# A change to a kernel

A Trainium2 kernel in Tile for eight cores. Each change is traced through the code before it is run; then its result is given, and at the end why.

## The inputs

From the reference program:

~~~python
kernel_name = 'mk_seq_postln_d1_jaxref_r8_f17f9a'
~~~

The reference program's inputs, by name, type and shape, before any split over the cores:

~~~text
L0_attn_x: bfloat16 [1, 1024, 512]
L0_attn_wq: bfloat16 [512, 4096]
L0_attn_wk: bfloat16 [512, 1024]
L0_attn_wv: bfloat16 [512, 1024]
L0_attn_wo: bfloat16 [4096, 512]
L0_ffn_ln_w: bfloat16 [512]
L0_ffn_gate_w: bfloat16 [1792, 512]
L0_ffn_up_w: bfloat16 [1792, 512]
L0_ffn_down_w: bfloat16 [512, 1792]
~~~

## The kernel

This version passes the check below.

~~~python
import numpy as np
import ml_dtypes
import concourse.bass as bass
from concourse import mybir
BF = mybir.dt.bfloat16
F32 = mybir.dt.float32
ALU = mybir.AluOpType
ACTF = mybir.ActivationFunctionType
ET = mybir.EngineType
T, HID, HD, NH = 1024, 512, 128, 4
GROUPS = [list(range(8))]
IT = 112
RMS_EPS = 1e-5
LN_EPS = 1e-5
SCALE = float(1.0 / np.sqrt(HD))
T0 = (5, 0)
NT = (3, 5)
M = (48, 80)
def input_shard_spec():
    c = ("core_a", "core_b", "hbm")
    return {
        "L0_attn_wq": (None, c),
        "L0_attn_wk": (None, c),
        "L0_attn_wv": (None, c),
        "L0_attn_wo": (c, None),
        "L0_ffn_gate_w": (c, None),
        "L0_ffn_up_w": (c, None),
        "L0_ffn_down_w": (None, c),
    }
def _rope_tables():
    THETA, FACTOR, HI_FF, LO_FF, ORIG_MAX = (500000.0, 8.0, 4.0, 1.0, 1024)
    inv = 1.0 / THETA ** (np.arange(0, HD, 2, dtype=np.float64) / HD)
    wavelen = 2.0 * np.pi / inv
    low_wl = ORIG_MAX / LO_FF
    high_wl = ORIG_MAX / HI_FF
    smooth = (ORIG_MAX / wavelen - LO_FF) / (HI_FF - LO_FF)
    scaled = np.where(wavelen > low_wl, inv / FACTOR, inv)
    mid = (wavelen <= low_wl) & (wavelen >= high_wl)
    scaled = np.where(mid, (1 - smooth) * inv / FACTOR + smooth * inv, scaled)
    inv = scaled.astype(np.float32)
    pos = np.arange(T, dtype=np.float32)
    fr = pos[:, None] * inv[None, :]
    emb = np.concatenate([fr, fr], axis=-1)
    return np.cos(emb).T.copy(), np.sin(emb).T.copy()
def _sel():
    sel = np.zeros((128, 5, 80), np.float32)
    for p in range(128):
        for t in range(5):
            sel[p, t, 16 * t + p % 16] = 1.0
    return sel.reshape(128, 400).astype(ml_dtypes.bfloat16)
def kernel(tc, ins, outs):
    nc = tc.nc
    out = outs[0]
    x = ins["L0_attn_x"]
    cos_np, sin_np = _rope_tables()
    sin_np[64:128] *= -1.0
    tab = nc.inline_tensor(
        np.concatenate([cos_np, sin_np], axis=1).astype(ml_dtypes.bfloat16), name="ropetab"
    )
    cst = nc.inline_tensor(_sel(), name="constmats")
    with (
        tc.sbuf_pool(name="w", bufs=1) as wp,
        tc.sbuf_pool(name="pt", bufs=4) as pp,
        tc.sbuf_pool(name="tmp", bufs=2) as tp,
        tc.psum_pool(name="ps_s", bufs=2) as ps_s,
        tc.psum_pool(name="ps_o", bufs=2) as ps_o,
        tc.psum_pool(name="ps_m", bufs=2) as ps_m,
    ):
        warm = wp.tile([128, 512], BF, name="warm")
        nc.vector.memset(warm[:], 0.0)
        warm2 = wp.tile([128, 1], BF, name="warm2")
        ident_t = wp.tile([128, 128], BF, name="ident")
        ident = ident_t[:]
        mask_t = wp.tile([128, 128], BF, name="mask")
        mask = mask_t[:]
        sel = wp.tile([128, 5, 80], BF, name="sel")
        x_sb = wp.tile([128, 8, HID], BF, name="x_sb")
        wq = wp.tile([128, 4, 512], BF, name="wq")
        wk = wp.tile([128, 4, 128], BF, name="wk")
        wv = wp.tile([128, 4, 128], BF, name="wv")
        wo = wp.tile([128, 4, 512], BF, name="wo")
        tabs = wp.tile([128, 2, T], BF, name="tabs")
        gw = wp.tile([IT, 2, HID], BF, name="gw")
        uw = wp.tile([IT, 2, HID], BF, name="uw")
        dw = wp.tile([128, 4, 2 * IT], BF, name="dw")
        lnw = wp.tile([128, 4], BF, name="lnw")
        xres = [wp.tile([M[c], HID], BF, name=f"xres{c}") for c in range(2)]
        nc.gpsimd.memset(ident, 1.0)
        nc.gpsimd.affine_select(
            ident, ident, pattern=[[1, 128]], compare_op=ALU.is_equal, fill=0.0, base=0, channel_multiplier=-1
        )
        nc.gpsimd.memset(mask, 1.0)
        nc.gpsimd.affine_select(
            mask, mask, pattern=[[1, 128]], compare_op=ALU.is_ge, fill=0.0, base=0, channel_multiplier=-1
        )
        slab = wp.tile([128, 2816], BF, name="slab")
        wall = wp.tile([128, 8, 2816], BF, name="wall")
        pieces = (((0, 1), (2,)), ((0, 1, 2, 3, 4),))
        send = [[wp.tile([128, len(p), HID], BF, name=f"send{c}{i}") for i, p in enumerate(pieces[c])] for c in (0, 1)]
        recv = [[wp.tile([128, len(p), HID], BF, name=f"recv{c}{i}") for i, p in enumerate(pieces[c])] for c in (0, 1)]
        res = [wp.tile([M[c], HID], BF, name=f"res{c}") for c in range(2)]
        gat = [wp.tile([M[c], 8, HID], BF, name=f"gat{c}") for c in range(2)]
        mhalf = wp.tile([80, 1], F32, name="mhalf")
        nc.gpsimd.memset(mhalf[:], -0.5)
        v1 = wp.tile([128, 8, 129], BF, name="v1")
        nc.gpsimd.memset(v1[:, :, 128:129], 1.0)
        nc.gpsimd.memset(slab[64:128, 1792:2816], 0.0)
        xT = wp.tile([128, 4, T], BF, name="xT")
        kq = wp.tile([128, 1 + NH, T], BF, name="kq")
        aT = [wp.tile([128, NH, 128 * NT[c]], BF, name=f"aT{c}") for c in range(2)]
        with (
            tc.collective(
                replica_groups=GROUPS,
                shared_outs=[wall[:], gat[0][:], gat[1][:]] + [r[:] for rc in recv for r in rc],
                sems=6,
            ) as cc,
            tc.manual_schedule(engines={ET.PE, ET.SP}),
        ):
            xv = x[0].rearrange("(t p) h -> p t h", p=128)
            tabv = tab[:, :].rearrange("p (c t) -> p c t", c=2)
            def load_x(eng, t, n=1):
                eng.dma_start(out=x_sb[:, t : t + n, :], in_=xv[:, t : t + n, :])
            load_x(nc.sync, 0)
            load_x(nc.scalar, 1)
            load_x(nc.sync, 2)
            load_x(nc.scalar, 3)
            nc.sync.dma_start(out=wk[:], in_=ins["L0_attn_wk"].rearrange("(p k) n -> p k n", p=128))
            nc.scalar.dma_start(out=wq[:], in_=ins["L0_attn_wq"].rearrange("(p k) n -> p k n", p=128))
            nc.sync.dma_start(out=tabs[:, :, 0:512], in_=tabv[:, :, 0:512])
            load_x(nc.sync, 4, 2)
            load_x(nc.sync, 6, 2)
            nc.sync.dma_start(out=wv[:], in_=ins["L0_attn_wv"].rearrange("(p k) n -> p k n", p=128))
            nc.sync.dma_start(out=tabs[:, :, 512:1024], in_=tabv[:, :, 512:1024])
            def load_gu():
                nc.sync.dma_start(out=lnw[:], in_=ins["L0_ffn_ln_w"].rearrange("(k p) -> p k", p=128))
                nc.sync.dma_start(out=gw[:], in_=ins["L0_ffn_gate_w"].rearrange("(k p) n -> p k n", p=IT))
                nc.sync.dma_start(out=uw[:], in_=ins["L0_ffn_up_w"].rearrange("(k p) n -> p k n", p=IT))
            def load_dw():
                nc.sync.dma_start(out=dw[:], in_=ins["L0_ffn_down_w"].rearrange("(k p) n -> p k n", p=128))
            def load_rest():
                nc.sync.dma_start(out=wo[:], in_=ins["L0_attn_wo"].rearrange("(k p) n -> p k n", p=128))
                nc.sync.dma_start(out=sel[:], in_=cst[:, :].rearrange("p (t m) -> p t m", t=5))
                pid = nc.sync.partition_id()
                xr = x[0].rearrange("(m r) h -> m r h", r=8)
                for c in (1, 0):
                    nc.sync.dma_start(
                        out=xres[c][:],
                        in_=xr[16 * T0[c] : 16 * T0[c] + M[c], bass.ds(pid, 1), :].rearrange("m r h -> m (r h)"),
                    )
            nc.scalar.activation(warm2[:], warm[:, 0:1], ACTF.Exp)
            pw = ps_m.tile([128, 512], F32, name="psm")
            for _ in range(7):
                nc.tensor.matmul(pw[:], warm[:, 0:128], warm[:], start=True, stop=True)
            def xtr(t):
                pool, name = ((ps_o, "pso"), (ps_m, "psm"))[t % 2]
                pt = pool.tile([128, 4, 128], BF, name=name)
                for k in range(4):
                    nc.tensor.transpose(pt[:, k, :], x_sb[:, t, k : HID : 4], ident)
                if t % 2 == 0:
                    nc.vector.tensor_copy(xT[:, :, bass.ts(t, 128)], pt[:])
                else:
                    nc.scalar.copy(xT[:, :, bass.ts(t, 128)], pt[:])
            def proj_rope(i, half, dma=True):
                ps = ps_s.tile([128, 2, 512], F32, name="pss")
                for b in range(2):
                    ii, hf = (i + b, half) if half is not None else (i, b)
                    for k in range(4):
                        w = wk[:, k, :] if ii == 0 else wq[:, k, 128 * ii - 128 : 128 * ii]
                        nc.tensor.matmul(ps[:, b, :], w, xT[:, k, bass.ts(hf, 512)], start=k == 0, stop=k == 3)
                if half is not None:
                    dst = kq[:, i : i + 2, bass.ts(half, 512)]
                    cos, sin = (
                        tabs[:, a, bass.ts(half, 512)].unsqueeze(1).to_broadcast([128, 2, 512]) for a in range(2)
                    )
                else:
                    dst = kq[:, i, :].rearrange("p (b t) -> p b t", b=2)
                    cos, sin = (tabs[:, a, :].rearrange("p (b t) -> p b t", b=2) for a in range(2))
                raw = tp.tile([128, 2, 512], BF, name="raw")
                t1 = tp.tile([128, 2, 512], BF, name="t1")
                t2 = tp.tile([128, 2, 512], BF, name="t2")
                if dma:
                    nc.scalar.copy(raw[:], ps[:])
                    u = tp.tile([128, 2, 512], BF, name="u")
                    nc.vector.tensor_mul(u[:], raw[:], sin)
                    nc.sync.dma_start(out=t2[0:64], in_=u[64:128])
                    nc.sync.dma_start(out=t2[64:128], in_=u[0:64])
                    nc.gpsimd.tensor_mul(t1[:], raw[:], cos)
                    nc.vector.tensor_add(dst, t1[:], t2[:])
                else:
                    for b in range(2):
                        nc.scalar.copy(raw[:, b], ps[:, b])
                        nc.vector.tensor_mul(t2[0:64, b], raw[64:128, b], sin[64:128, b])
                        nc.vector.tensor_mul(t2[64:128, b], raw[0:64, b], sin[0:64, b])
                        nc.vector.tensor_mul(t1[:, b], raw[:, b], cos[:, b])
                        nc.vector.tensor_add(dst[:, b], t1[:, b], t2[:, b])
            def vproj(g):
                pv = ps_m.tile([128, 4, 128], F32, name="psm")
                for t in range(4):
                    for k in range(4):
                        nc.tensor.matmul(
                            pv[:, t, :], xT[:, k, bass.ts(4 * g + t, 128)], wv[:, k, :], start=k == 0, stop=k == 3
                        )
                nc.scalar.copy(v1[:, 4 * g : 4 * g + 4, 0:128], pv[:])
            def slab_gu(wi, wt):
                pt = ps_m.tile([128, 4, 2, IT], BF, name="psm")
                for k in range(4):
                    for i in range(2):
                        nc.tensor.transpose(pt[:, k, i, :], wt[:, i, bass.ts(k, 128)], ident[0:IT, 0:IT])
                nc.vector.tensor_mul(
                    slab[:, 896 * wi : 896 * wi + 896].rearrange("p (k i) -> p k i", k=4),
                    pt[:].rearrange("p k a b -> p k (a b)"),
                    lnw[:].unsqueeze(2).to_broadcast([128, 4, 2 * IT]),
                )
            def slab_d():
                pt = ps_m.tile([IT, 2, 512], BF, name="psm")
                for i in range(2):
                    for k in range(4):
                        nc.tensor.transpose(pt[:, i, bass.ts(k, 128)], dw[:, k, bass.ts(i, IT)], ident)
                nc.scalar.copy(slab[0:IT, 1792:2816], pt[:].rearrange("p a b -> p (a b)"))
                inc = cc.remote_dma_broadcast_einops(
                    wall[:], slab[:], remote_sem=cc.sems[0], repeat="R p c -> S p R c"
                )
                cc.wait_inc(cc.sems[0], inc, acquire=[wall[:]])
            PLAN = {
                1: (
                    ([(0, 0, 0, 0, 4), (1, 0, 1, 1, 3)], (0, 4, 2)),
                    (
                        [(0, 0, 2, 2, 2), (0, 2, 3, 3, 1), (0, 3, 0, 4, 1)]
                        + [(1, 0, 4, 4, 1), (1, 1, 1, 4, 1), (1, 2, 2, 4, 1), (1, 3, 3, 4, 1)],
                        (0, 2, 3),
                    ),
                ),
                0: (
                    ([(0, 0, 0, 5, 3), (1, 0, 1, 5, 3)], None),
                    ([(0, 0, 2, 5, 3), (1, 0, 3, 5, 3)], None),
                    ([(0, 0, 4, 5, 3), (1, 0, 5, 5, 3)], (3, 1, 1)),
                    ([(0, 0, 6, 6, 2), (0, 2, 7, 7, 1)], (0, 2, 2)),
                ),
            }
            st = {}
            def s_group(c, h, g):
                if g == 0:
                    st[c, h] = dict(P=pp.tile([128, 2816], BF, name="P"), at={}, tot=0)
                d = st[c, h]
                blocks, diag = PLAN[c][g]
                ps = ps_s.tile([128, 2, 512], F32, name="pss")
                n0 = sum(b[4] for b in blocks if b[0] == 0)
                n1 = sum(b[4] for b in blocks if b[0] == 1)
                for bank, o, j, t, n in blocks:
                    nc.tensor.matmul(
                        ps[:, bank, 128 * o : 128 * (o + n)], kq[:, 0, bass.ts(j, 128)],
                        kq[:, 1 + h, 128 * t : 128 * (t + n)], start=True, stop=True,
                    )
                    for i in range(n):
                        d["at"][j, t + i] = d["tot"] + 128 * (n0 * bank + o + i)
                dst = d["P"][:, d["tot"] : d["tot"] + 128 * (n0 + n1)]
                if n0 == n1:
                    dst, src = dst.rearrange("p (b q) -> p b q", b=2), ps[:, :, 0 : 128 * n0]
                else:
                    src = ps[:].rearrange("p a b -> p (a b)")[:, 0 : 128 * (n0 + n1)]
                nc.scalar.activation(dst, src, ACTF.Exp, scale=SCALE)
                if diag:
                    o, step, n = diag
                    o = d["tot"] + 128 * o
                    blk = d["P"][:, o : o + 128 * step * n].rearrange("p (b q) -> p b q", b=n)[:, :, 0:128]
                    nc.vector.tensor_mul(blk, blk, mask.unsqueeze(1).to_broadcast([128, n, 128]))
                d["tot"] += 128 * (n0 + n1)
            def av(c, h, ts):
                d = st[c, h]
                if "an" not in d:
                    d["an"] = pp.tile([128, 5, 128], BF, name="an")
                n, t0 = len(ts), ts[0]
                po = ps_o.tile([128, 3, 129], F32, name="pso")
                for i, ti in enumerate(ts):
                    t = T0[c] + ti
                    for j in range(t + 1):
                        o = d["at"][j, t]
                        nc.tensor.matmul(po[:, i, :], d["P"][:, o : o + 128], v1[:, j, :], start=j == 0, stop=j == t)
                rl = tp.tile([128, 3], F32, name="rl")
                nc.vector.reciprocal(rl[:, 0:n], po[:, 0:n, 128])
                nc.vector.tensor_mul(
                    d["an"][:, t0 : t0 + n, :], po[:, 0:n, 0:128], rl[:, 0:n].unsqueeze(2).to_broadcast([128, n, 128])
                )
            def tr(c, h, ts):
                pt = ps_m.tile([128, 5, 128], BF, name="psm")
                n = len(ts)
                for i, t in enumerate(ts):
                    nc.tensor.transpose(pt[:, i, :], st[c, h]["an"][:, t, :], ident)
                nc.vector.tensor_copy(
                    aT[c][:, h, 128 * ts[0] : 128 * (ts[0] + n)], pt[:, 0:n, :].rearrange("p a b -> p (a b)")
                )
            def oproj(c, t):
                po = ps_m.tile([128, 512], F32, name="psm")
                for h in range(NH):
                    nc.tensor.matmul(
                        po[:], aT[c][:, h, bass.ts(t, 128)], wo[:, h, :], start=h == 0, stop=h == NH - 1
                    )
                i = [t in p for p in pieces[c]].index(True)
                dst = send[c][i][:, t - pieces[c][i][0], :]
                if c == 0 and t == 2:
                    nc.vector.tensor_copy(dst[:, 0:256], po[:, 0:256])
                    nc.scalar.copy(dst[:, 256:512], po[:, 256:512])
                elif t % 2 == 0:
                    nc.vector.tensor_copy(dst, po[:])
                else:
                    nc.scalar.copy(dst, po[:])
                if t == pieces[c][i][-1]:
                    sem = cc.sems[1 + (2 if c == 1 else i)]
                    inc = cc.remote_dma_broadcast_einops(
                        recv[c][i][:].rearrange("p t h -> p (t h)"),
                        send[c][i][:].rearrange("p t h -> p (t h)"),
                        remote_sem=sem,
                        rearrange="R (a S) c -> S (R a) c",
                    )
                    cc.wait_inc(sem, inc, acquire=[recv[c][i][:]])
            def ln(halves, m, dsts):
                s6 = tp.tile([80, 2, 6], F32, name="s6")
                for i in range(2):
                    nc.vector.bn_stats(s6[0:m, i], halves[i])
                mv = tp.tile([80, 2], F32, name="mv")
                nc.vector.bn_aggr(mv[0:m], s6[0:m])
                for dst, rms in dsts:
                    vv = tp.tile([80, 1], F32, name=f"vv{rms}")
                    if rms:
                        nc.vector.tensor_scalar(
                            vv[0:m], mv[0:m, 1:2], 1.0 + RMS_EPS, LN_EPS * RMS_EPS, op0=ALU.mult, op1=ALU.add
                        )
                    else:
                        nc.vector.tensor_scalar_add(vv[0:m], mv[0:m, 1:2], LN_EPS)
                    rs = tp.tile([80, 1], F32, name=f"rs{rms}")
                    nc.gpsimd.tensor_tensor(rs[0:m], vv[0:m], mhalf[0:m], op=ALU.pow)
                    nb = tp.tile([80, 1], F32, name=f"nb{rms}")
                    nc.vector.scalar_tensor_tensor(
                        nb[0:m], rs[0:m], -1.0, mv[0:m, 0:1], op0=ALU.mult, op1=ALU.mult
                    )
                    nc.scalar.activation(
                        dst[:, 256:512], halves[1], ACTF.Identity, scale=rs[0:m], bias=nb[0:m]
                    )
                    nc.vector.tensor_scalar(
                        dst[:, 0:256], halves[0], mv[0:m, 0:1], rs[0:m], op0=ALU.subtract, op1=ALU.mult
                    )
            fs = [{}, {}]
            def ysum(c):
                m = M[c]
                halves = []
                for i in range(2):
                    py_t = ps_o.tile([128, 256], F32, name="pso")
                    py, cs = py_t[0:m, :], bass.ts(i, 256)
                    halves.append(py)
                    nc.tensor.matmul(py, ident[0:m, 0:m], xres[c][:, cs], start=True, stop=False)
                    for k, p in enumerate(pieces[c]):
                        for b, t in enumerate(p):
                            nc.tensor.matmul(
                                py, sel[:, t, 0:m], recv[c][k][:, b, cs], start=False, stop=t == NT[c] - 1
                            )
                nx = tp.tile([80, HID], BF, name="nx")
                z = tp.tile([80, HID], BF, name="z")
                ln(halves, m, [(nx[0:m], 1), (z[0:m], 0)])
                fs[c].update(nx=nx, z=z)
            def nxtr(c):
                m = M[c]
                pt = ps_m.tile([128, 4, 128], BF, name="psm")
                for k in range(4):
                    nc.tensor.transpose(pt[:, k, 0:m], fs[c]["nx"][0:m, bass.ts(k, 128)], ident[0:m, 0:m])
                nxT = tp.tile([128, 4, 80], BF, name="nxT")
                nc.vector.tensor_copy(nxT[:, :, 0:m], pt[:, :, 0:m])
                fs[c]["nxT"] = nxT
                fs[c]["hT"] = tp.tile([128, 16, 80], BF, name="hT")
            def gateup(c, q):
                m = M[c]
                nxT, hT = fs[c]["nxT"], fs[c]["hT"]
                if c == 1:
                    pg_t = ps_s.tile([128, 2, 512], F32, name="pss")
                    pg = pg_t[:, :, 0 : 4 * m]
                else:
                    if q % 2 == 0:
                        fs[c]["pg"] = ps_s.tile([128, 2, 512], F32, name="pss")
                    pg = fs[c]["pg"][:, q % 2, 0 : 8 * m].rearrange("p (w n) -> p w n", w=2)
                for i in range(4):
                    r, ii = (4 * q + i) // 2, i % 2
                    for w in range(2):
                        for k in range(4):
                            o = 896 * w + k * 224 + ii * IT
                            nc.tensor.matmul(
                                pg[:, w, i * m : i * m + m], wall[:, r, o : o + 128], nxT[:, k, 0:m],
                                start=k == 0, stop=k == 3,
                            )
                g, u = pg[0:IT, 0, :], pg[0:IT, 1, :]
                th = tp.tile([IT, 320], F32, name="th")
                nc.scalar.activation(th[:, 0 : 4 * m], g, ACTF.Tanh, scale=0.5)
                nc.vector.scalar_tensor_tensor(
                    th[:, 0 : 4 * m], th[:, 0 : 4 * m], 1.0, g, op0=ALU.add, op1=ALU.mult
                )
                nc.vector.scalar_tensor_tensor(
                    hT[0:IT, 4 * q : 4 * q + 4, 0:m],
                    th[:, 0 : 4 * m].rearrange("p (a b) -> p a b", a=4),
                    0.5,
                    u.rearrange("p (a b) -> p a b", a=4),
                    op0=ALU.mult, op1=ALU.mult,
                )
            def down(c, q):
                m = M[c]
                if q == 0:
                    fs[c]["pd"] = ps_m.tile([128, 4, 128], F32, name="psm")
                pd = fs[c]["pd"]
                for i in range(4 * q, 4 * q + 4):
                    for hc in range(4):
                        o = 1792 + 512 * (i % 2) + 128 * hc
                        nc.tensor.matmul(
                            pd[:, hc, 0:m], wall[0:IT, i // 2, o : o + 128], fs[c]["hT"][0:IT, i, 0:m],
                            start=i == 0 and hc == 0, stop=i == 15 and hc == 3, skip_group_check=True,
                        )
                if q == 3:
                    yT = tp.tile([128, 4, 80], BF, name="yT")
                    nc.vector.tensor_copy(yT[:, :, 0:m], pd[:, :, 0:m])
                    fs[c]["yT"] = yT
            def back(c):
                m = M[c]
                pool, name = ((ps_o, "pso"), (ps_m, "psm"))[c]
                halves = []
                for i in range(2):
                    pf_t = pool.tile([128, 256], F32, name=name)
                    pf = pf_t[0:m, :]
                    halves.append(pf)
                    nc.tensor.matmul(
                        pf, ident[0:m, 0:m], fs[c]["z"][0:m, bass.ts(i, 256)], start=True, stop=False,
                        skip_group_check=True,
                    )
                    for b in range(2):
                        nc.tensor.matmul(
                            pf[:, bass.ts(b, 128)], fs[c]["yT"][:, 2 * i + b, 0:m], ident, start=False, stop=b == 1,
                            skip_group_check=True,
                        )
                ln(halves, m, [(res[c][:], 0)])
                inc = cc.remote_dma_broadcast_einops(
                    gat[c][:], res[c][:], remote_sem=cc.sems[4 + c], repeat="R p c -> S p R c"
                )
                cc.wait_inc(cc.sems[4 + c], inc, acquire=[gat[c][:]])
                ov = out[0].rearrange("(m r) h -> m r h", r=8)
                nc.sync.dma_start(out=ov[16 * T0[c] : 16 * T0[c] + m], in_=gat[c][:])
            for t in range(4):
                xtr(t)
            proj_rope(0, 0, dma=False)
            proj_rope(2, 0, dma=False)
            load_gu()
            load_dw()
            for t in range(4, 8):
                xtr(t)
            vproj(0)
            proj_rope(4, None)
            s_group(1, 0, 0)
            load_rest()
            proj_rope(0, 1)
            s_group(1, 1, 0)
            proj_rope(2, 1)
            vproj(1)
            s_group(1, 2, 0)
            slab_gu(0, gw)
            slab_gu(1, uw)
            s_group(1, 3, 0)
            slab_d()
            av(1, 0, (0, 1))
            av(1, 1, (0, 1))
            s_group(1, 0, 1)
            av(1, 2, (0, 1))
            s_group(1, 1, 1)
            av(1, 0, (2, 3, 4))
            av(1, 3, (0, 1))
            s_group(1, 2, 1)
            av(1, 1, (2, 3, 4))
            tr(1, 0, range(5))
            s_group(1, 3, 1)
            av(1, 2, (2, 3, 4))
            tr(1, 1, range(5))
            s_group(0, 0, 0)
            av(1, 3, (2, 3, 4))
            tr(1, 2, range(5))
            s_group(0, 0, 1)
            s_group(0, 0, 2)
            tr(1, 3, range(5))
            oproj(1, 0)
            s_group(0, 0, 3)
            oproj(1, 1)
            for h in range(NH):
                for g in range(4):
                    if h < NH - 1:
                        s_group(0, h + 1, g)
                    if h == 0 and g < 3:
                        oproj(1, g + 2)
                    if g == 1 and h > 0:
                        tr(0, h - 1, range(3))
                    if h == 3 and g == 0:
                        ysum(1)
                    if g == 1:
                        av(0, h, (0, 1))
                    if g == 3:
                        av(0, h, (2,))
            tr(0, 3, (0, 1))
            nxtr(1)
            oproj(0, 0)
            oproj(0, 1)
            tr(0, 3, (2,))
            oproj(0, 2)
            for q in range(4):
                gateup(1, q)
            ysum(0)
            for q in range(4):
                down(1, q)
            back(1)
            nxtr(0)
            for q in range(4):
                gateup(0, q)
            for q in range(4):
                down(0, q)
            back(0)
~~~

## The check

Each version is built for the chip and then run in the instruction-level simulator with its race detector on. The run must end, and the outputs must be finite and agree with the reference within bounds. A version can fail by a data race, a semaphore race, a deadlock, NaN or inf, wrong values, a read of memory that it has not written, or a refusal by the build. The simulator fills memory that was never written with NaN and refuses most reads of bytes that still belong to an earlier tile. Tile gives a tile its slot at its first write; tiles of one tag take their slots in the order in which the code first writes them, while other ready work may be reordered; a deadlock over slots is found when the kernel is built. The race detector takes semaphore waits and drains, with what follows from them, as order. Queue order serves between TensorE's matmuls and transposes, except in the row-tile case below; on another engine it does not order a compute instruction's write after an earlier compute instruction's read, whatever the distance. It also counts as data races, when nothing orders them, two engines on one PSUM bank and 32-partition quadrant, reads included; two matmuls from different row tiles of one tiling mode into one bank and quadrant; and two Pool instructions in which different Q7 cores both read or both write the same 16 partitions, the cores being counted from each operand's start partition. A wait on an engine's compute instruction covers its earlier compute instructions. Most reads of SBUF or PSUM bytes last written under another tensor's name are refused, padding included.

## Change 1, to the kernel above

~~~diff
--- before.py
+++ after.py
@@ -152,21 +152,31 @@
             for _ in range(7):
                 nc.tensor.matmul(pw[:], warm[:, 0:128], warm[:], start=True, stop=True)
             def xtr(t):
-                pool, name = ((ps_o, "pso"), (ps_m, "psm"))[t % 2]
+                pool, name = ((ps_s, "pss"), (ps_m, "psm"), (ps_s, "pss"), (ps_o, "pso"))[t // 2]
                 pt = pool.tile([128, 4, 128], BF, name=name)
                 for k in range(4):
                     nc.tensor.transpose(pt[:, k, :], x_sb[:, t, k : HID : 4], ident)
-                if t % 2 == 0:
+                if t in (0, 2):
                     nc.vector.tensor_copy(xT[:, :, bass.ts(t, 128)], pt[:])
+                elif t in (4, 6):
+                    nc.gpsimd.tensor_copy(xT[:, :, bass.ts(t, 128)], pt[:])
                 else:
                     nc.scalar.copy(xT[:, :, bass.ts(t, 128)], pt[:])
             def proj_rope(i, half, dma=True):
-                ps = ps_s.tile([128, 2, 512], F32, name="pss")
+                if dma:
+                    ps = ps_s.tile([128, 2, 512], F32, name="pss")
+                    pb = [ps[:, b, :] for b in range(2)]
+                else:
+                    pool, name = ((ps_o, "pso"), (ps_m, "psm"))[i // 2]
+                    pb = []
+                    for b in range(2):
+                        p1 = pool.tile([128, 512], F32, name=name)
+                        pb.append(p1[:])
                 for b in range(2):
                     ii, hf = (i + b, half) if half is not None else (i, b)
                     for k in range(4):
                         w = wk[:, k, :] if ii == 0 else wq[:, k, 128 * ii - 128 : 128 * ii]
-                        nc.tensor.matmul(ps[:, b, :], w, xT[:, k, bass.ts(hf, 512)], start=k == 0, stop=k == 3)
+                        nc.tensor.matmul(pb[b], w, xT[:, k, bass.ts(hf, 512)], start=k == 0, stop=k == 3)
                 if half is not None:
                     dst = kq[:, i : i + 2, bass.ts(half, 512)]
                     cos, sin = (
@@ -188,7 +198,7 @@
                     nc.vector.tensor_add(dst, t1[:], t2[:])
                 else:
                     for b in range(2):
-                        nc.scalar.copy(raw[:, b], ps[:, b])
+                        nc.scalar.copy(raw[:, b], pb[b])
                         nc.vector.tensor_mul(t2[0:64, b], raw[64:128, b], sin[64:128, b])
                         nc.vector.tensor_mul(t2[64:128, b], raw[0:64, b], sin[0:64, b])
                         nc.vector.tensor_mul(t1[:, b], raw[:, b], cos[:, b])
@@ -206,17 +216,16 @@
                 for k in range(4):
                     for i in range(2):
                         nc.tensor.transpose(pt[:, k, i, :], wt[:, i, bass.ts(k, 128)], ident[0:IT, 0:IT])
-                nc.vector.tensor_mul(
-                    slab[:, 896 * wi : 896 * wi + 896].rearrange("p (k i) -> p k i", k=4),
-                    pt[:].rearrange("p k a b -> p k (a b)"),
-                    lnw[:].unsqueeze(2).to_broadcast([128, 4, 2 * IT]),
+                nc.gpsimd.tensor_copy(
+                    slab[:, 896 * wi : 896 * wi + 896], pt[:].rearrange("p k a b -> p (k a b)")
                 )
             def slab_d():
                 pt = ps_m.tile([IT, 2, 512], BF, name="psm")
                 for i in range(2):
                     for k in range(4):
                         nc.tensor.transpose(pt[:, i, bass.ts(k, 128)], dw[:, k, bass.ts(i, IT)], ident)
-                nc.scalar.copy(slab[0:IT, 1792:2816], pt[:].rearrange("p a b -> p (a b)"))
+                nc.gpsimd.tensor_copy(slab[0:IT, 1792:2816], pt[:].rearrange("p a b -> p (a b)"))
+            def gather_w():
                 inc = cc.remote_dma_broadcast_einops(
                     wall[:], slab[:], remote_sem=cc.sems[0], repeat="R p c -> S p R c"
                 )
@@ -342,11 +351,16 @@
             fs = [{}, {}]
             def ysum(c):
                 m = M[c]
-                halves = []
+                if c == 1:
+                    py_t = ps_s.tile([128, 2, 512], F32, name="pss")
+                    halves = [py_t[0:m, i, 0:256] for i in range(2)]
+                else:
+                    halves = []
+                    for i in range(2):
+                        py_t = ps_o.tile([128, 256], F32, name="pso")
+                        halves.append(py_t[0:m, :])
                 for i in range(2):
-                    py_t = ps_o.tile([128, 256], F32, name="pso")
-                    py, cs = py_t[0:m, :], bass.ts(i, 256)
-                    halves.append(py)
+                    py, cs = halves[i], bass.ts(i, 256)
                     nc.tensor.matmul(py, ident[0:m, 0:m], xres[c][:, cs], start=True, stop=False)
                     for k, p in enumerate(pieces[c]):
                         for b, t in enumerate(p):
@@ -363,7 +377,9 @@
                 for k in range(4):
                     nc.tensor.transpose(pt[:, k, 0:m], fs[c]["nx"][0:m, bass.ts(k, 128)], ident[0:m, 0:m])
                 nxT = tp.tile([128, 4, 80], BF, name="nxT")
-                nc.vector.tensor_copy(nxT[:, :, 0:m], pt[:, :, 0:m])
+                nc.vector.tensor_mul(
+                    nxT[:, :, 0:m], pt[:, :, 0:m], lnw[:].unsqueeze(2).to_broadcast([128, 4, m])
+                )
                 fs[c]["nxT"] = nxT
                 fs[c]["hT"] = tp.tile([128, 16, 80], BF, name="hT")
             def gateup(c, q):
@@ -373,9 +389,9 @@
                     pg_t = ps_s.tile([128, 2, 512], F32, name="pss")
                     pg = pg_t[:, :, 0 : 4 * m]
                 else:
-                    if q % 2 == 0:
-                        fs[c]["pg"] = ps_s.tile([128, 2, 512], F32, name="pss")
-                    pg = fs[c]["pg"][:, q % 2, 0 : 8 * m].rearrange("p (w n) -> p w n", w=2)
+                    pool, name = ((ps_s, "pss"), (ps_o, "pso"))[q // 2]
+                    pg_t = pool.tile([128, 2, 192], F32, name=name)
+                    pg = pg_t[:]
                 for i in range(4):
                     r, ii = (4 * q + i) // 2, i % 2
                     for w in range(2):
@@ -447,18 +463,19 @@
             for t in range(4, 8):
                 xtr(t)
             vproj(0)
-            proj_rope(4, None)
+            slab_gu(0, gw)
+            slab_gu(1, uw)
             s_group(1, 0, 0)
             load_rest()
+            proj_rope(4, None)
+            slab_d()
+            s_group(1, 1, 0)
             proj_rope(0, 1)
-            s_group(1, 1, 0)
+            s_group(1, 2, 0)
             proj_rope(2, 1)
             vproj(1)
-            s_group(1, 2, 0)
-            slab_gu(0, gw)
-            slab_gu(1, uw)
+            gather_w()
             s_group(1, 3, 0)
-            slab_d()
             av(1, 0, (0, 1))
             av(1, 1, (0, 1))
             s_group(1, 0, 1)
~~~

### Trace

1. The diff, hunk by hunk.
- `xtr`: pool choice becomes `[t // 2]` over pss, psm, pss, pso; the copy out of `pt` goes to VectorE for t = 0, 2, to `nc.gpsimd.tensor_copy` for t = 4, 6, to ScalarE for odd t.
- `proj_rope`: with `dma=False` the two halves take two one-bank tiles from pso (i=0) or psm (i=2) instead of one two-bank pss tile.
- `slab_gu`: the VectorE multiply by `lnw` becomes `nc.gpsimd.tensor_copy` from `pt` into `slab`.
- `slab_d`: ScalarE copy becomes `nc.gpsimd.tensor_copy`; the broadcast moves to `gather_w`.
- `ysum(1)`: one pss tile of two banks instead of two pso tiles.
- `nxtr`: the copy becomes a multiply by `lnw`.
- `gateup(0, q)`: one tile [128, 2, 192] per q, from pss then pso.
- Order: slab work earlier, `proj_rope(4, None)` later, `gather_w` after `vproj(1)`.

2. Memory of `pt` in `xtr`. The three pools are `tc.psum_pool(name="ps_s", bufs=2)`, `ps_o` and `ps_m`, so every choice in the new tuple is PSUM, as a transpose's output must be. For t = 0, `[0]` gives pss, VectorE reads; t = 1, pss, ScalarE; t = 2, 3 psm; t = 4: `[2]`, pss, and `elif t in (4, 6)` issues `nc.gpsimd.tensor_copy(xT[...], pt[:])`. The source is `pt[:]`, PSUM, [128, 4, 128] bf16. Question: may GpSimd read it? The Trainium skill's page on PSUM states that GpSimd can neither read nor write PSUM, and that any GpSimd op with a PSUM operand fails the back end's BIR verifier with "GPSIMD Instructions cannot access PSUM". The call names `nc.gpsimd` outright, not `nc.any`, so no engine choice stands between the code and that rule. The operand is illegal; nothing in the diff routes around it.

3. `slab_gu`. `pt = ps_m.tile([128, 4, 2, IT], BF, name="psm")` is PSUM, 4·2·112·2 = 1792 bytes, one bank. `nc.gpsimd.tensor_copy(slab[:, 896 * wi : ...], pt[:]...)` reads it. The shapes agree at 896 elements, and the layout (k, i, IT) matches the earlier k-major one. The engine is the fault again.

4. `slab_d`. `pt` is [112, 2, 512] bf16, 2048 bytes in ps_m, read by `nc.gpsimd.tensor_copy` into `slab[0:IT, 1792:2816]`. This is a third site of the same kind. The earlier `nc.gpsimd.memset(slab[64:128, 1792:2816], 0.0)` overlaps partitions 64 to 111; Tile tracks that write after write, since dependences are kept.

5. `proj_rope` with `dma=False`: calls are (0, 0) and (2, 0). `[i // 2]` gives pso for 0 and psm for 2. Each `p1` is [128, 512] F32, 2048 bytes, one bank. pso's slot is sized to the largest tile of the tag: [128, 3, 129] F32 is 1548 bytes, padded to 2048, so it stays one bank. Pools total 2·2 + 2 + 2 = 8 banks, as before. For i = 0, two pso tiles are taken, both slots; their ScalarE copies free them before later pso users. `pb[b]` is 2-D [128, 512] and `raw[:, b]` is [128, 512], so the copy matches. That hunk closes.

6. `xtr` slots. t = 6, 7 take pso after `proj_rope(0, 0)` has released both; t = 4, 5 take pss whose earlier users t = 0, 1 have readers on VectorE and ScalarE. First writes on PE follow code order: proj(0), proj(2), then xtr 4 to 7. No cycle appears: each earlier tile's reader depends on earlier PE work, and none on later PE work.

7. `load_rest` is now issued after `s_group(1, 0, 0)` and before `proj_rope(4, None)`; `wo`, `sel` and `xres` are read much later. `proj_rope(4, None)` puts its `t2` DMAs on SP after those loads and writes `kq[:, 4, :]`, head 3 (1 + h = 4), first read in `s_group(1, 3, 0)`, which still comes after it. `s_group(1, 0, 0)` reads `kq[:, 0]` blocks 0 and 1 and `kq[:, 1]` at t = 0 to 3, and 4 at most within n: (0,0,0,0,4) covers t 0–3, (1,0,1,1,3) covers 1–3. All lie in half 0, from `proj_rope(0, 0)`. `s_group(1, 1, 0)` reads `kq[:, 2]` half 0, also from there, and `s_group(1, 2, 0)` `kq[:, 3]` from `proj_rope(2, 0)`. These close.

8. `lnw` move. `nx` is laid out [m, HID] and transposed by contiguous 128-column blocks k, so partition p of block k is hidden index 128k + p; `lnw` is loaded with `"(k p) -> p k"`. The product over `unsqueeze(2)` matches, and scaling the activation instead of the weight is the same sum algebraically. One PSUM input and one SBUF input on VectorE are allowed.

9. `ysum(1)`: `py_t[0:m, i, 0:256]` uses separate banks for i = 0 and 1, so the `start` of the second does not clear the first. `gateup(0)`: [128, 2, 192] F32 is 1536 bytes, one bank; each (w, i) group of four matmuls finishes before the next `start`, so cleared bits harm no open group. `g` is `pg[0:IT, 0, :]`, 192 = 4·48 columns, matching `th[:, 0 : 4 * m]`.

10. `gather_w` follows `slab_gu` and `slab_d` in code, and dependences on `slab` hold it until those copies. `wall` is read only after `wait_inc` acquires it.

11. Weighing. Steps 5 to 10 find sound dataflow. Steps 2, 3 and 4 find five instructions (t = 4, t = 6, two in `slab_gu`, one in `slab_d`) on GpSimd with a PSUM source. They are unconditional and met when the kernel is built, ahead of any simulation. The forecast is a refusal by the build.

Verdict before the run: the build refuses it (chance of passing: 2 in 100).

### Result

The version was refused by the build.

~~~text
ValueError: I-259 (InstTensorCopy): ins[0], tensor 'pss_254', is in PSUM, which the Pool engine (nc.gpsimd) cannot read or write, and the compiler refuses it. Issue this instruction on nc.vector or nc.scalar, or give it a tensor in SBUF
~~~

## Trying a fix

Step 2 found this: 'pss_254' in I-259 is the `pt` of `xtr(4)`, the only pss tile that `nc.gpsimd.tensor_copy` reads. Steps 3 and 4 name the sites behind it. Every copy out of PSUM needs VectorE or ScalarE; all four printed lines move.

~~~diff
--- before.py
+++ after.py
@@ -160,5 +160,5 @@
                     nc.vector.tensor_copy(xT[:, :, bass.ts(t, 128)], pt[:])
                 elif t in (4, 6):
-                    nc.gpsimd.tensor_copy(xT[:, :, bass.ts(t, 128)], pt[:])
+                    nc.vector.tensor_copy(xT[:, :, bass.ts(t, 128)], pt[:])
                 else:
                     nc.scalar.copy(xT[:, :, bass.ts(t, 128)], pt[:])
@@ -217,5 +217,5 @@
                     for i in range(2):
                         nc.tensor.transpose(pt[:, k, i, :], wt[:, i, bass.ts(k, 128)], ident[0:IT, 0:IT])
-                nc.gpsimd.tensor_copy(
+                nc.vector.tensor_copy(
                     slab[:, 896 * wi : 896 * wi + 896], pt[:].rearrange("p k a b -> p (k a b)")
                 )
@@ -225,5 +225,5 @@
                     for k in range(4):
                         nc.tensor.transpose(pt[:, i, bass.ts(k, 128)], dw[:, k, bass.ts(i, IT)], ident)
-                nc.gpsimd.tensor_copy(slab[0:IT, 1792:2816], pt[:].rearrange("p a b -> p (a b)"))
+                nc.scalar.copy(slab[0:IT, 1792:2816], pt[:].rearrange("p a b -> p (a b)"))
             def gather_w():
                 inc = cc.remote_dma_broadcast_einops(
~~~

No Pool instruction then names a PSUM tile: the remaining ones work on SBUF. PSUM stays at 2·2 + 2 + 2 = 8 banks, and no tile's reader needs later TensorE work, so no slot cycle is expected. `slab` is complete before `gather_w`. The risk is a second fault in the new order or in the bf16 product with `lnw` in `nxtr`, which the refused build never reached; both look sound. Chance of passing: 90 in 100.

The patched version passed the check.

The build accepts the kernel and the check passes, though it was not run on a chip. The patch cures the fault and gives up the move of these copies to the Pool engine, so VectorE and ScalarE carry them. The statement before the run that "all four printed lines move" is false: three calls are changed, which issue five instructions. No run tested the three hunks alone, so the choice of engine at each is not separately proven.

## Why change 1 failed

The deciding rule comes from the message and from the Trainium skill's page on PSUM: the Pool engine, `nc.gpsimd`, can neither read nor write PSUM, and the build refuses an instruction that tries. The call names its engine outright, so Tile does not choose another one as it would for `nc.any`. The earlier kernel was protected because it read these tiles only on VectorE and ScalarE.

On a chip. The build refuses this version, so no program exists and nothing reaches a chip.

The trace in hindsight. The forecast of a refusal was right. Step 2 decided it, and the count of five in step 11 is correct.

Step 7 is false in "`s_group(1, 1, 0)` reads `kq[:, 2]` half 0, also from there": `proj_rope(0, 0)` writes `kq[:, 0:2]`, so `kq[:, 2]` comes from `proj_rope(2, 0)`, which still runs earlier.

Step 5 is false in treating [128, 3, 129] F32, 1548 bytes, as "the largest tile of the tag": the new `p1` is 2048 bytes, still one bank.

The patched version keeps what steps 5 to 10 examined, apart from the engine of the five copies, so its pass bears out for the check their finding that the rest of the change is sound.

To carry over. When a change moves an instruction to `nc.gpsimd`, trace each of its operands, source and destination, to its pool for every value of the branch condition: a tile from a `psum_pool` is illegal there, however the shapes and dependences work out.
